# A change to a kernel

A Trainium2 kernel in raw Bass. Each change is traced through the code before it is run; then its result is given, and at the end why.

## The kernel

This version passes the check below. Parts that the changes do not touch are left out, as marked.

~~~python
from contextlib import ExitStack
import numpy as np
import concourse.bass as bass
from concourse import mybir
F32, F32R, F16, I32 = mybir.dt.float32, mybir.dt.float32r, mybir.dt.float16, mybir.dt.int32
ALU, ACT, AX = mybir.AluOpType, mybir.ActivationFunctionType, mybir.AxisListType
EPS = 1e-5
N, D, E, R, HEADS = 1250, 512, 40000, 4, 8
P = 128
T, NT = 10, 125
C = D // P
DH = D // HEADS
FF1, FFN = 2 * D, 1408
K1, KF = FF1 // P, FFN // P
GROUPS_PER_TILE, GW = 4, 32
# ... lines 16 to 18 left out
ROUND, HALF = 10, 5
# ... lines 20 to 24 left out
def program(nc, a, out):
# ... lines 26 to 28 left out
    with top:
        def sem(name):
            return top.enter_context(nc.semaphore(name))
        def tensors(stack):
            return lambda name, shape, dt=F32: stack.enter_context(nc.sbuf_tensor(name, shape, dt))
        bank = [top.enter_context(nc.psum_tensor(f"bank{i}", [P, 512], F32)) for i in range(8)]
        sb = tensors(top)
# ... lines 36 to 38 left out
        st = ExitStack()
        sb = tensors(st)
        ctxbd = sb("ctxbd", [P, 4, P])
        ksumbd = sb("ksumbd", [P, 4, P])
        st.close()
        sb = tensors(top)
# ... lines 45 to 52 left out
        st = ExitStack()
        sb = tensors(st)
        wrawA = [sb(f"wrawA{s}", [P, K1 * P]) for s in range(2)]
        tmpA = [sb(f"tmpA{s}", [P, CHW]) for s in range(2)]
        at = sb("at", [P, CHW])
# ... lines 58 to 64 stand in the diff
        qs = sb("qs", [P, 5, KF])
        low = ExitStack()
        sb = tensors(low)
        xn = sb("xn", [NT, T, D])
        qT = sb("qT", [P, C, N])
        st = ExitStack()
        sb = tensors(st)
        wstage = sb("wstage", [P, 3, C, D])
        ei = sb("ei", [P, 3, EB, P], I32)
# ... lines 74 to 77 left out
        gbi = sb("gbi", [P, G + 1], I32)
        tni = sb("tni", [P, EB], I32)
        tn = sb("tn", [P, EB])
        tnr = sb("tnr", [P, EB])
        ga = sb("ga", [P, G + 1])
        gv = sb("gv", [P, EB, 2, G + 1])
# ... lines 84 to 107 stand in the diff
        idx = sb("idx", [P, 2, HALF], I32)
        gb = sb("gb", [P, G + 1])
        bounds = sb("bounds", [1, 2 * (G + 1)], I32)
# ... lines 111 to 117 stand in the diff
        zero16 = sb("zero16", [P, D], F16)
        one16 = sb("one16", [P, 2], F16)
        ones = sb("ones", [P, 2])
# ... lines 121 to 124 left out
        rdeg = sb("rdeg", [NT, 1])
        st6 = sb("st6", [NT, 6])
        mv = sb("mv", [NT, 2])
        sd = sb("sd", [NT, 1])
        rs = sb("rs", [NT, 1])
        st.close()
        st = ExitStack()
        sb = tensors(st)
# ... lines 133 to 135 left out
        sb = tensors(up)
# ... lines 137 to 142 left out
        sb = tensors(st)
# ... lines 144 to 146 left out
        st = ExitStack()
        sb = tensors(st)
# ... lines 149 to 151 left out
        sb = tensors(up)
# ... lines 153 to 163 left out
        sb = tensors(st)
        whD, wlD = [sb("whD0", [P, KF * P], F32R)], [sb("wlD0", [P, KF * P], F32R)]
        outTD = sb("outTD", [P, N])
        whD.append(sb("whD1", [P, KF * P], F32R))
        wlD.append(sb("wlD1", [P, KF * P], F32R))
        wrawD = [wrawD0, sb("wrawD1", [P, KF * P])]
        wqD = [wqD0, sb("wqD1", [P, KF * P])]
        st.close()
# ... lines 172 to 175 left out
        def S(name):
            if name not in s:
                s[name] = sem(name)
            return s[name]
# ... lines 180 to 186 stand in the diff
            var_ready=1, sd_ready=1, x1_ready=1, soft_step=6, tail_step=7)
        def cur(name, i, k=1):
            return PER_TILE[name] * (i + 1) + k
        def prev(name, i):
            return PER_TILE[name] * (i + 1)
        def start_credit(eng, names):
            for n in names:
                eng.sem_inc(S(n), PER_TILE[n])
        def transposes(dst_bank, src_of, n, rows, cols, width):
            for c in range(n):
                last = nc.tensor.transpose(dst_bank[0:cols, c * width:c * width + rows], src_of(c), ident[0:rows, 0:rows])
            return last
        def bview(b, n, w):
            return b[:, 0:n * w].rearrange("p (c w) -> p c w", c=n)
        TS, QK, SPS, AGG, CTX = bank[1], (bank[2], bank[3]), bank[4], bank[5], (bank[6], bank[7])
        TP = bank[0]
        SUMT = (TS, bank[3], TS, TS)
        CNT = bank[0][:, 504:505]
        DEG = bank[0][0:NT, 506:508]
        MARK = bank[0][:, 508:509]
        CREDIT = 4
        PASS_COUNTS = dict(loaded=0) | {k: CREDIT for k in ("whi", "wlo", "mm", "wT", "quant", "outT", "backT", "backed", "used")}
        class Pass:
# ... lines 210 to 226 left out
            def cur(self, what, u, k=None):
                m = self.per[what]
                return u * m + (self.base[what] + (m if k is None else k))
            def prev(self, what, u):
                return u * self.per[what] + self.base[what]
# ... lines 232 to 241 left out
        TB = (bank[6], bank[7])
        XB = bank[3:6]
        MB = ((bank[0], bank[1], bank[2]), (bank[3], bank[4], bank[5]))
# ... lines 245 to 249 left out
        def f32(v):
            return v.bitcast(F32)
# ... lines 252 to 262 left out
        def _(sp):
            xv = x.rearrange("(t p) f -> p t f", p=NT)
            for h in range(2):
                ts = slice(h * T // 2, (h + 1) * T // 2)
                sp.dma_start(xn[0:112, ts, :], xv[0:112, ts, :]).then_inc(S(f"x_loaded{h}"), 16)
                sp.dma_start(xn[112:NT, ts, :], xv[112:NT, ts, :]).then_inc(S(f"x_loaded{h}"), 16)
            sp.wait_ge(S("epad"), 1)
            full = (EB - 1) * P
            rest = E // P - full
            for n, v in enumerate((src, dst, typ)):
                sp.dma_start(ei[:, n, 0:EB - 1, :], v[0:full * P].rearrange("(b t e) -> t b e", t=P, e=P)).then_inc(S("edges_loaded"), 16)
                sp.dma_start(ei[0:rest, n, EB - 1, :], v[full * P:(full + rest) * P].rearrange("(t e) -> t e", e=P)).then_inc(S("edges_loaded"), 16)
                sp.dma_start(ei[rest:rest + 1, n, EB - 1, 0:E % P], v[(full + rest) * P:E].rearrange("(t e) -> t e", t=1)).then_inc(S("edges_loaded"), 16)
            for n, m in enumerate(("q", "k", "v")):
                sp.dma_start(wstage[:, n, :, :], a["L0_mix_W" + m].rearrange("(b p) f -> p b f", p=P)).then_inc(S(f"w{m}_loaded"), 16)
            for n, v in (("bq", "L0_mix_bq"), ("bk", "L0_mix_bk"), ("bv", "L0_mix_bv"),
                         ("self_b", "L0_gnn_self_b"), ("ln1_w", "L0_gnn_ln1_w"), ("ln1_b", "L0_gnn_ln1_b")):
                sp.dma_start(bcast[n][:, :], a[v].rearrange("(o f) -> o f", o=1).broadcast_to([NT, D])).then_inc(S("biases_loaded"), 16)
            for r in range(R):
                sp.dma_start(relb[r * GW:(r + 1) * GW, :], a["L0_gnn_rel_b"][r:r + 1, :].broadcast_to([GW, D])).then_inc(S("biases_loaded"), 16)
            sp.dma_start(selfW[:, :, :], a["L0_gnn_self_W"].rearrange("(c p) f -> p c f", p=P)).then_inc(S("selfW_loaded"), 16)
            sp.dma_start(b1c[:, :], a["L0_gnn_b1"].rearrange("(c p) -> p c", p=P), allow_slow_non_contiguous=True).then_inc(S("biases_loaded"), 16)
            for h in range(2):
                ts = slice(h * T // 2, (h + 1) * T // 2)
                sp.wait_ge(S("xlo_ready"), (h + 1) * T // 2)
                sp.wait_ge(S("xhi_ready"), (h + 1) * T // 2)
                sp.dma_start(xg.rearrange("(t p) f -> p t f", p=NT)[:, ts, :], xgst[:, ts, :]).then_inc(xg_stored[h], 16)
            sp.wait_ge(S("wT_ps"), 3 * C)
            sp.wait_ge(S("bound_int"), 1)
            sp.wait_ge(S("edge_out"), 2)
            sp.wait_ge(S("consts_vec"), N_CONSTS)
            for k in range(2):
                sp.wait_ge(xg_stored[k], 16)
            for r in range(R):
                sp.wait_ge(S("group_done"), cur("group_done", 0, r + 1))
                sp.dma_start(relW[:, r * C:(r + 1) * C, :], a["L0_gnn_rel_W"][r].rearrange("(c p) f -> p c f", p=P)).then_inc(S("relW_loaded"), 16)
            def load(p, u, sl):
                sp.wait_ge(p.s(p.raw_free, sl), p.prev(p.raw_free, u))
# ... lines 301 to 303 left out
                sp.dma_start(dst_ap, p.src(u, sl)).then_inc(p.s("loaded", sl), 16)
            def load_pass(p):
                with sp.Fori(0, p.U) as u:
                    for sl in range(2):
# ... lines 308 to 313 stand in the diff
            sp.wait_ge(S("pair_ready"), W1.U)
            for sl in range(2):
                load(WP, 0, sl)
            for sl in range(2):
                sp.wait_ge(W2.s("wlo", sl), W2.cur("wlo", W2.U - 1))
            sp.dma_start(yx[0:112, :, :], xv[0:112, :, :]).then_inc(S("x_again"), 16)
            sp.dma_start(yx[112:NT, :, :], xv[112:NT, :, :]).then_inc(S("x_again"), 16)
            for sl in range(2):
                sp.wait_ge(W2.s("mm", sl), W2.cur("mm", W2.U - 1))
            for n in bcast2:
                sp.dma_start(bcast2[n][:, :], row("L0_mix_bp" if n == "bp" else "L0_gnn_" + n)).then_inc(S("bias2_loaded"), 16)
# ... lines 325 to 328 left out
            for sl in range(2):
                sp.wait_ge(GU.s("mm", sl), GU.cur("mm", GU.U - 1))
# ... lines 331 to 335 left out
            for o in range(2 * WD.U):
                sp.wait_ge(WD.s("backed", o % 2), WD.cur("backed", o // 2))
                sp.dma_start(ov[0:112, :, o * P:(o + 1) * P], yx[0:112, :, o * P:(o + 1) * P]).then_inc(S("out_stored"), 16)
                sp.dma_start(ov[112:NT, :, o * P:(o + 1) * P], yx[112:NT, :, o * P:(o + 1) * P]).then_inc(S("out_stored"), 16)
            sp.wait_ge(S("out_stored"), 16 * 4 * WD.U)
        @block.gpsimd
        def _(pool):
# ... lines 343 to 349 left out
            nc.gpsimd.iota(gbi[:, 0:G], pattern=[[NT, T], [GW, 4]], base=0, channel_multiplier=0).then_inc(S("consts_iota"), 1)
            nc.gpsimd.memset(gbi[:, G:G + 1], N).then_inc(S("consts_iota"), 1)
            nc.gpsimd.iota(tni[:, :], pattern=[[P, EB]], base=0, channel_multiplier=1).then_inc(S("consts_iota"), 1)
            nc.gpsimd.iota(ikey[:, :], pattern=[[KEY, R], [1, GW]], base=0, channel_multiplier=0).then_inc(S("consts_iota"), 1)
            nc.gpsimd.iota(gmi[:, :, :], pattern=[[-1, 4], [0, GW]], base=0, channel_multiplier=1).then_inc(S("consts_iota"), 1)
# ... lines 355 to 377 left out
            with pool.Fori(0, W1.U) as u:
                for sl in range(2):
                    for ch, (n0, n1) in enumerate(CH):
                        g = (bass.ds(2 * u + sl, 1), slice(n0, n1))
                        pool.wait_ge(S("phi"), 6 * u + (3 * sl + ch + 1))
                        G_.tensor_tensor(gl[:, g[0], g[1]].rearrange("p o n -> p (o n)"), tmpA[(3 * sl + ch) % 2][:, 0:n1 - n0],
                                         f32(gh[:, g[0], g[1]]).rearrange("p o n -> p (o n)"), ALU.subtract).then_inc(S("plo"), 1)
            pool.wait_ge(S("b2_loaded"), 16)
            pool.wait_ge(S("x1c_ps"), T)
            for t in range(T):
                G_.tensor_tensor(xn[:, t, :], xn[:, t, :], b2[:, :], ALU.add).then_inc(S("b2_added"), 1)
            for pr in range(C):
                pool.wait_ge(S("attn_hi"), pr + 1)
                G_.tensor_tensor(x1l[:, pr, :], qT[:, pr, :], f32(x1h[:, pr, :]), ALU.subtract).then_inc(S("attn_lo"), 1)
            pool.wait_ge(S("bias2_loaded"), 48)
            G_.tensor_tensor(bcast2["bp"][:, :], bcast2["bp"][:, :], bcast2["ln2_b"][:, :], ALU.add).then_inc(S("bias_sum"), 1)
            pool.wait_ge(S("bias_sum"), 1)
            def quantised(p, u, sl):
                pool.wait_ge(S("quant_step"), quant_at(p, u, sl, QSTEPS))
                w, wq = p.raw[sl][:, 0:p.K * P], p.q[sl][:, 0:p.K * P]
                G_.tensor_tensor(wq, wq, w, ALU.add).then_inc(p.s("quant", sl), 1)
            for t in range(T):
                pool.wait_ge(S("ln2_scaled"), t + 1)
                G_.tensor_tensor(xn[:, t, :], xn[:, t, :], bcast2["bp"][:, :], ALU.add).then_inc(S("ln2_ready"), 1)
            quantised(GU, 0, 0)
            quantised(GU, 0, 1)
            def gateup(u, last):
# ... lines 405 to 409 left out
                for ch, (n0, n1) in enumerate(CH):
                    pool.wait_ge(S("sil"), 3 * u + (ch + 1))
                    G_.tensor_tensor(hl[:, bass.ds(u, 1), n0:n1].rearrange("p o n -> p (o n)"), sg[ch][:, 0:n1 - n0],
                                     f32(hh[:, bass.ds(u, 1), n0:n1]).rearrange("p o n -> p (o n)"), ALU.subtract).then_inc(S("plo"), 1)
# ... lines 414 to 421 left out
        def _(act):
            start_credit(act, ["xs_ready", "xT_ready", "q_exp", "k_exp", "qT_saved", "S_saved", "ST_saved", "sd_ready"])
            pass_credit(act, ["whi", "outT", "used"])
            act.wait_ge(S("ln0_stats"), T + 1)
# ... lines 426 to 440 stand in the diff
                act.wait_ge(S("var_ready"), cur("var_ready", i))
                nc.scalar.activation(sd[:, :], mv[:, 1:2], ACT.Sqrt, bias=epsc[0:NT, 0:1]).then_inc(S("sd_ready"), 1)
            def tile(i, first):
                def save_S(j):
                    act.wait_ge(S("group_done"), cur("group_done", i, j + 1))
                    if j == 0:
                        act.wait_ge(S("cnt_ready"), prev("cnt_ready", i))
                    nc.scalar.copy(cntb[:, j:j + 1], CNT).then_inc(S("S_saved"), 1)
                    nc.scalar.activation(S_sb[:, j % 2, :], SPS[:, :], ACT.Copy, scale=1.0 / XSCALE).then_inc(S("S_saved"), 1)
                def save_ST(j):
                    act.wait_ge(S("ST_ps"), cur("ST_ps", i, j + 1))
                    nc.scalar.copy(ST[:, :, :, GW * j:GW * (j + 1)],
                                   SUMT[j][:, :].rearrange("p (c t d) -> p c t d", c=C, t=R)).then_inc(S("ST_saved"), 1)
                save_S(0)
# ... lines 455 to 460 stand in the diff
                save_ST(0)
                save_ST(1)
                if not first:
                    tail_sd(i - 1)
                save_S(2)
                act.wait_ge(S("q_shift"), cur("q_shift", i))
                nc.scalar.activation(qf[:, :], qf[:, :], ACT.Exp).then_inc(S("q_exp"), 1)
                act.wait_ge(S("k_shift"), cur("k_shift", i))
# ... lines 469 to 472 left out
                nc.scalar.copy(qT[:, :, bass.ds(i * NT, NT)], bview(TP, C, NT)).then_inc(S("qT_saved"), 1)
# ... lines 474 to 480 left out
            act.wait_ge(S("x1_ready"), cur("x1_ready", T - 1))
            act.wait_ge(S("ctx_bd_ready"), 1)
            act.wait_ge(S("rel_done"), cur("rel_done", T - 1))
            def weights_hi(p, u, sl):
                for ci, (k0, k1) in enumerate(p.chunks):
# ... lines 486 to 491 left out
                    if ci == 0:
                        act.wait_ge(p.s("mm", sl), p.prev("mm", u))
                    nc.scalar.copy(p.h[sl][:, k0 * P:k1 * P], source).then_inc(p.s("whi", sl), 1)
# ... lines 495 to 546 left out
            def attention_hi(u, sl):
# ... lines 548 to 551 left out
                nc.scalar.copy(x1h[:, 2 * u + sl, :], qT[:, 2 * u + sl, :]).then_inc(S("attn_hi"), 1)
# ... lines 553 to 558 left out
            def beside_chain(p, u, sl):
                if p is WP and (u, sl) == (0, 0):
                    act.wait_ge(S("ln2_rs"), 1)
                    for t in range(T):
                        nc.scalar.activation(xn[:, t, :], xn[:, t, :], ACT.Copy, scale=lnrs[:, t:t + 1]).then_inc(S("ln2_scaled"), 1)
            pair_operands(0)
            weights_hi(W1, 0, 0)
            for t in range(T):
                act.wait_ge(S("x1c_ps"), t + 1)
                nc.scalar.copy(x1h[:, :, t * NT:(t + 1) * NT], bview(XB[t % 3], C, NT)).then_inc(S("x1c_hi"), 1)
# ... lines 569 to 573 left out
            for t in range(T):
                act.wait_ge(S("n3c_ps"), t + 1)
                nc.scalar.copy(nh[:, :, t * NT:(t + 1) * NT], bview(XB[t % 3], C, NT)).then_inc(S("n3c_hi"), 1)
# ... lines 577 to 579 left out
        def _(pe):
            pe.sem_inc(S("attn_ps"), 3)
            start_credit(pe, ["xnT_ps", "q_ps", "k_ps", "v_ps", "self_ps", "qT_ps", "ctx_done", "group_done", "ST_ps", "rel_done"])
            pe.sem_inc(S("slots_used"), ROUND)
            pass_credit(pe, ["mm", "wT", "backT"])
            pe.wait_ge(S("consts_iota"), 1)
            def weights_T(n):
                pe.wait_ge(S(f"w{'qkv'[n]}_loaded"), 16)
                for c in range(C):
# ... lines 589 to 597 stand in the diff
            pe.wait_ge(S("bound_val"), N_BOUND)
            W2G = 2 * (G + 1)
# ... lines 600 to 605 stand in the diff
            for b in CTX:
# ... lines 607 to 612 stand in the diff
                for r in range(r0, r1):
                    for c in range(C):
                        nc.tensor.matmul(AGG[0:NT, :], ST[:, c, r, 0:NT], relW[:, r * C + c, :], start=r + c == 0, stop=False)
            def relation_biases(i):
                pe.wait_ge(S("A_ready"), cur("A_ready", i))
                av = A[:, :, :].rearrange("p g d -> p (g d)")[:, 0:NT]
                nc.tensor.matmul(AGG[0:NT, :], av, relb[:, :], start=False, stop=True)
                nc.tensor.matmul(DEG, av, ones[:, :], start=True, stop=True, skip_group_check=True).then_inc(S("rel_done"), 1)
            def tile(i, first):
                def neighbours(j):
                    lo = pe.value_load(bounds[0:1, bass.ds(i * 4 + j, 1)], min_val=0, max_val=ETILES)
                    hi = pe.value_load(bounds[0:1, bass.ds(i * 4 + (j + G + 1), 1)], min_val=0, max_val=ETILES)
                    pe.wait_ge(S("S_saved"), 2 * (i * 4 + j) + 8)
                    nc.tensor.matmul(SPS[:, :], zero16[:, 0:P], zero16[:, :], start=True, stop=False, skip_group_check=True)
# ... lines 627 to 633 stand in the diff
                    with pe.Fori(lo, hi, ROUND) as tb:
                        m = pe.snap(n, min_val=0, max_val=G * 33)
                        for h in range(2):
                            pe.wait_ge(S("oh_ready"), m * 2 + (h + 3))
                            for k in range(HALF):
                                slot = HALF * h + k
                                pe.wait_ge(gathered[slot], m * 16 + 16)
                                nc.tensor.matmul(SPS[:, :], oh[:, h, k, :], ring[:, slot, 0:D], start=False, stop=False, skip_group_check=True)
                                nc.tensor.matmul(SPS[:, :], oh[:, h, k, :], ring[:, slot, D:2 * D], start=False, stop=False, skip_group_check=True)
                                nc.tensor.matmul(CNT, oh[:, h, k, :], one16[:, 0:1], start=False, stop=False,
                                                 skip_group_check=True).then_inc(S("slots_used"), 1)
                        pe.reg_add(n, n, 1)
                    nc.tensor.matmul(MARK, zero16[:, 0:P], zero16[:, 0:1], start=False, stop=True,
                                     skip_group_check=True).then_inc(S("group_done"), 1)
# ... lines 648 to 657 stand in the diff
                neighbours(1)
                pe.wait_ge(S("S_saved"), 2 * (i * 4 + 1) + 10)
                pe.wait_ge(S("xs_ready"), cur("xs_ready", i))
# ... lines 661 to 687 stand in the diff
                    last = nc.tensor.matmul(CTX[pr // 2][:, 130 * (pr % 2):130 * (pr % 2) + 130], kf[:, pr * P:(pr + 1) * P], vf[:, pr, :],
                                            start=False, stop=True, skip_group_check=True)
                last.then_inc(S("ctx_done"), 1)
# ... lines 691 to 696 left out
            with pe.Fori(1, T) as i:
                pe.wait_ge(S("ST_saved"), prev("ST_saved", i))
# ... lines 699 to 702 left out
            def to_columns(name, ready, ch):
                t0 = 0 if ch == 0 else -(-CH[ch - 1][1] // NT)
                t1_ = -(-CH[ch][1] // NT)
                for t in range(t0, t1_):
# ... lines 707 to 710 left out
                    transposes(XB[t % 3], lambda c: xn[:, t, c * P:(c + 1) * P], C, NT, P, NT).then_inc(S(name + "_ps"), 1)
                for part in ("_hi", "_lo"):
                    pe.wait_ge(S(name + part), t1_)
            def weights_T2(p, u, sl, part, before=None):
# ... lines 715 to 719 left out
                for ci, (k0, k1) in list(enumerate(p.chunks))[2 * part:2 * part + 2]:
# ... lines 721 to 733 left out
                    last = transposes(TB[b % 2], lambda c: w[sl][:, (k0 + c) * P:(k0 + c + 1) * P], k1 - k0, P, P, P)
# ... lines 735 to 745 left out
            def products(p, u, sl, before=nothing, amid=nothing, after=nothing):
                for ch, (n0, n1) in enumerate(CH):
# ... lines 748 to 755 left out
                    for kc in range(p.K):
                        ws = slice(kc * P, (kc + 1) * P)
                        for wgt, mov in ((p.h, p.act[0]), (p.h, p.act[1]), (p.l, p.act[0])):
                            last = nc.tensor.matmul(MB[sl][ch][:, 0:w], wgt[sl][:, ws], mov[:, kc, n0:n1],
# ... lines 760 to 767 left out
            def back(p, u, sl, part, weights):
# ... lines 769 to 780 left out
                for q, (t0, t1_) in list(enumerate(BACK))[2 * part:2 * part + 2]:
                    for t in range(t0, t1_):
                        last = nc.tensor.transpose(TB[q % 2][0:NT, (t - t0) * P:(t - t0 + 1) * P],
# ... lines 784 to 817 left out
            def x1_tile_ready(t):
                pe.wait_ge(S("x1_ready"), cur("x1_ready", t))
                if t == 2:
                    pe.wait_ge(S("y_ready"), cur("y_ready", T - 1))
# ... lines 822 to 834 left out
            pe.wait_ge(S("v_biased"), cur("v_biased", T - 1))
# ... lines 836 to 839 left out
            run(GU, (WD, 0, 0), before_gu)
            chain(DOWN, {WD: before_wd})
# ... lines 842 to 848 stand in the diff
            dve.sem_inc(S("attn_full"), 1)
            dve.sem_inc(S("quant_step"), QSTEPS)
# ... lines 851 to 864 left out
            const(V.tensor_copy(gmask[:, :, :], gmi[:, :, :]))
            dve.wait_ge(S("consts_vec"), 7)
            for q in range(4):
                quad = gmask[GW * q:GW * (q + 1), :, :]
                last = V.tensor_scalar(quad, quad, float(GW * q), None, ALU.is_equal)
            const(last)
            dve.wait_ge(S("consts_mem"), 2)
            V.memset(bmask[0:DH, 0:DH], 1.0)
            const(V.memset(bmask[DH:P, DH:P], 1.0))
            V.memset(vf[:, :, P:130], 1.0)
            for t in range(T):
                if t % (T // 2) == 0:
                    dve.wait_ge(S(f"x_loaded{t // (T // 2)}"), 32)
                V.bn_stats(lnst[:, t, :], xn[:, t, :]).then_inc(S("ln0_stats"), 1)
            dve.wait_ge(S("ln0_stats"), T)
            for t in range(T):
                last = V.bn_aggr(lnmv[:, t, :], lnst[:, t, :])
            last.then_inc(S("ln0_stats"), 1)
            dve.wait_ge(S("edges_loaded"), 16 * 9)
            V.scalar_tensor_tensor(ekey[:, :, :], ei[:, 2, :, :], float(KEY), ei[:, 1, :, :], ALU.mult, ALU.add).then_inc(S("edge_prep"), 1)
# ... lines 885 to 894 left out
            bound(V.tensor_scalar(emin[:, :], emin[:, :], 1.0 - GW, None, ALU.add), False)
            bound(V.tensor_scalar(tnr[:, :], tn[:, :], -1.0, 400.0, ALU.mult, ALU.add))
            for b in range(EB):
                bound(V.tensor_scalar(ga[:, :], gb[:, :], emin[:, b:b + 1], None, ALU.is_ge))
                bound(V.scalar_tensor_tensor(ga[:, :], gb[:, :], emax[:, b:b + 1], ga[:, :], ALU.is_le, ALU.mult))
                bound(V.tensor_scalar(gv[:, b, 0, :], ga[:, :], tnr[:, b:b + 1], None, ALU.mult), False)
                bound(V.scalar_tensor_tensor(gv[:, b, 1, :], ga[:, :], tn[:, b:b + 1], ga[:, :], ALU.mult, ALU.add))
# ... lines 902 to 905 left out
            for t in range(T):
                V.tensor_scalar(xn[:, t, :], xn[:, t, :], lnmv[:, t, 0:1], lnrs[:, t:t + 1], ALU.subtract, ALU.mult).then_inc(S("xn_rows"), 1)
            dve.wait_ge(S("edge_T"), 1)
            V.tensor_copy(keyT[:, :], bank[4][:, 0:EB * P]).then_inc(S("edge_out"), 1)
            V.tensor_copy(srcT[:, :], bank[5][:, 0:EB * P]).then_inc(S("edge_out"), 1)
            dve.wait_ge(S("bound_T"), 1)
            V.reduce_max(gm[:, :], bank[6][0:2 * (G + 1), 0:EB * P], AX.X).then_inc(S("bound_max"), 1)
            dve.wait_ge(S("bound_T"), 2)
            V.tensor_scalar(gr[:, :], bank[7][0:1, 0:2 * (G + 1)], -1.0, 400.0, ALU.mult, ALU.add).then_inc(S("bound_row"), 1)
            dve.wait_ge(S("bound_row"), 1)
            V.tensor_scalar(bounds[:, 0:G + 1], gr[:, 0:G + 1], float(ETILES - 1), None, ALU.min)
            V.tensor_copy(bounds[:, G + 1:], bank[7][0:1, G + 1:2 * (G + 1)]).then_inc(S("bound_int"), 1)
            for t in range(T):
# ... lines 919 to 924 stand in the diff
                lo = dve.value_load(bounds[0:1, bass.ds(g, 1)], min_val=0, max_val=ETILES)
                hi = dve.value_load(bounds[0:1, bass.ds(g + (G + 1), 1)], min_val=0, max_val=ETILES)
                m = dve.snap(n, min_val=0, max_val=G * 33)
                dve.wait_ge(S("oh_ready"), m * 2 + 2)
                V.tensor_scalar(iotaG[:, :], iotaK[:, :], gb[:, bass.ds(g, 1)], None, ALU.add).then_inc(S("iotaG_ready"), 1)
                with dve.Fori(lo, hi, ROUND) as tb:
                    m = dve.snap(n, min_val=0, max_val=G * 33)
                    for h in range(2):
                        dve.wait_ge(S("slots_used"), m * ROUND + HALF * (h + 1))
                        dve.wait_ge(S("iotaG_ready"), g + 1)
                        V.tensor_tensor(oh[:, h, :, :], iotaG[:, :].rearrange("p (o c) -> p o c", o=1).broadcast_to([P, HALF, P]),
                                        keyT[:, bass.ds(tb + HALF * h, HALF)].rearrange("p (k o) -> p k o", o=1).broadcast_to([P, HALF, P]),
                                        ALU.is_equal).then_inc(S("oh_ready"), 1)
                    dve.reg_add(n, n, 1)
            dve.wait_ge(S("edge_out"), 2)
            dve.wait_ge(S("bound_int"), 1)
            for k in range(2):
                dve.wait_ge(xg_stored[k], 16)
            dve.wait_ge(S("wT_ps"), 3 * C)
            dve.wait_ge(S("biases_loaded"), 16 * 11)
            onehots(0)
            def heads(v):
                return v[:, :].rearrange("p (h e) -> p h e", h=HEADS)
            def over(v):
                return v[:, :].rearrange("p (h o) -> p h o", o=1).broadcast_to([NT, HEADS, DH])
            def tail(i):
                dve.wait_ge(S("rel_done"), cur("rel_done", i))
                V.tensor_scalar(rdeg[:, :], DEG[:, 0:1], 1.0, None, ALU.max).then_inc(S("tail_step"), 1)
# ... lines 953 to 972 stand in the diff
                    dve.wait_ge(S(name + "_ps"), cur(name + "_ps", i))
                    V.tensor_tensor(z[:, :], b[0:NT, :], bcast["b" + name][:, :], ALU.add).then_inc(S(name + "_biased"), 1)
# ... lines 975 to 977 left out
                    V.tensor_tensor(heads(z), heads(z), over(mx), ALU.subtract).then_inc(S(name + "_shift"), 1)
                def normed(name, z, sm, k):
# ... lines 980 to 984 left out
                    V.tensor_tensor(heads(z), heads(z), over(sm), ALU.mult).then_inc(S(name + "_soft"), 1)
                onehots(i * 4 + 1)
# ... lines 987 to 992 stand in the diff
                dve.wait_ge(S("ctx_done"), prev("ctx_done", i))
                shifted(QK[1], "k", kf, mxk, 2)
                normed("q", qf, smq, 3)
                normed("k", kf, smk, 5)
                onehots(i * 4 + 4)
                dve.wait_ge(S("v_ps"), cur("v_ps", i))
# ... lines 999 to 1004 stand in the diff
                dve.wait_ge(S("S_saved"), cur("S_saved", i, 8))
                V.transpose(cntT[:, :], cntb[:, :]).then_inc(S("cnt_ready"), 1)
                dve.wait_ge(S("cnt_ready"), cur("cnt_ready", i))
                V.tensor_tensor(A[:, :, :], gmask[:, :, :], cntT[:, :].rearrange("p (o d) -> p o d", o=1).broadcast_to([P, 4, GW]),
                                ALU.mult).then_inc(S("A_ready"), 1)
# ... lines 1010 to 1014 left out
            for pr in range(4):
                o = 130 * (pr % 2)
                V.tensor_tensor(ctxbd[:, pr, :], CTX[pr // 2][:, o:o + P], bmask[:, :], ALU.mult)
                last = V.tensor_scalar(ksumbd[:, pr, :], bmask[:, :], CTX[pr // 2][:, o + P:o + P + 1], None, ALU.mult)
            last.then_inc(S("ctx_bd_ready"), 1)
            def columns_lo(name, hi, lo, t):
                dve.wait_ge(S(name + "_hi"), t + 1)
                nodes = slice(t * NT, (t + 1) * NT)
                V.tensor_tensor(lo[:, :, nodes], bview(XB[t % 3], C, NT), f32(hi[:, :, nodes]), ALU.subtract).then_inc(S(name + "_lo"), 1)
            def weights_lo(p, u, sl):
                for ci, (k0, k1) in enumerate(p.chunks):
                    dve.wait_ge(p.s("whi", sl), p.cur("whi", u, ci + 1))
                    source = TB[tb_of(p, sl, ci)][:, 0:(k1 - k0) * P] if p.transposed else p.raw[sl][:, 0:p.K * P]
                    V.tensor_tensor(p.l[sl][:, k0 * P:k1 * P], source, f32(p.h[sl][:, k0 * P:k1 * P]), ALU.subtract).then_inc(p.s("wlo", sl), 1)
            def quantise(p, u, sl):
# ... lines 1030 to 1034 left out
                if not (isinstance(u, int) and u == 0):
                    dve.wait_ge(p.s("wT", sl), p.prev("wT", u))
# ... lines 1037 to 1040 left out
                V.tensor_scalar(qs[:, 1, 0:K], qs[:, 0, 0:K], 1.0 / P, EPS, ALU.mult, ALU.add).then_inc(step, 1)
                dve.wait_ge(step, at_step(2))
                for n, m in enumerate((0.5, -0.5, -1.0)):
                    V.tensor_scalar(qs[:, 2 + n, 0:K], qs[:, 1, 0:K], m, None, ALU.mult).then_inc(step, 1)
                dve.wait_ge(step, at_step(5))
                for k, g in groups:
                    last = V.tensor_scalar(wq[:, g], w[:, g], qs[:, 2, k:k + 1], None, ALU.is_gt)
                last.then_inc(step, 1)
                dve.wait_ge(step, at_step(6))
                for k, g in groups:
                    last = V.scalar_tensor_tensor(wq[:, g], w[:, g], qs[:, 3, k:k + 1], wq[:, g], ALU.is_lt, ALU.subtract)
                last.then_inc(step, 1)
                dve.wait_ge(step, at_step(7))
                for k, g in groups:
                    last = V.scalar_tensor_tensor(wq[:, g], wq[:, g], qs[:, 4, k:k + 1], w[:, g], ALU.mult, ALU.subtract)
# ... lines 1056 to 1196 left out
~~~

## The check

Each version is built for the chip and then run in the instruction-level simulator with its race detector on. The run must end, and the outputs must be finite and agree with the reference within bounds. A version can fail by a data race, a semaphore race, a deadlock, NaN or inf, wrong values, a read of memory that it has not written, or a refusal by the build. The simulator fills memory that was never written with NaN and refuses most reads of bytes that still belong to an earlier tile.

## Change 1, to the kernel above

~~~diff
--- before.py
+++ after.py
@@ -58,7 +58,9 @@
         b2 = sb("b2", [NT, D])
         st.close()
         st = ExitStack()
-        xgst = tensors(st)("xgst", [NT, T, 2 * D], F16)
+        sb = tensors(st)
+        wqkvl = [sb(f"wqkvl{c}", [P, 3, D], F32R) for c in range(C - 1)]
+        xs = sb("xs", [NT, D])
         st.close()
         sb = tensors(top)
         yx = sb("yx", [NT, T, D])
@@ -84,24 +86,27 @@
         gm = sb("gm", [2 * (G + 1), 1])
         gr = sb("gr", [1, 2 * (G + 1)])
         ikey = sb("ikey", [P, P], I32)
+        gmi = sb("gmi", [P, 4, GW], I32)
+        xgst = sb("xgst", [NT, T, 2 * D], F16)
         st.close()
         st = ExitStack()
         sb = tensors(st)
         ST = sb("ST", [P, C, R, P])
         S_sb = sb("S_sb", [P, 2, D])
         t1 = sb("t1", [NT, D])
-        y1 = sb("y1", [NT, D])
         qf = sb("qf", [NT, D])
         kf = sb("kf", [NT, D])
         relW = sb("relW", [P, R * C, D])
         vf = sb("vf", [NT, 4, 130])
-        wqkv = sb("wqkv", [P, C, 3, D])
+        wqkvh = sb("wqkvh", [P, C, 3, D], F32R)
+        wqkvl.append(sb("wqkvl3", [P, 3, D], F32R))
         selfW = sb("selfW", [P, C, D])
         ring = sb("ring", [P, ROUND, 2 * D], F16)
         bcast = {n: sb("b_" + n, [NT, D]) for n in ("bq", "bk", "bv", "self_b", "ln1_w", "ln1_b")}
         relb = sb("relb", [P, D])
-        xs = sb("xs", [NT, D])
         xT = sb("xT", [P, C, NT])
+        xTh = sb("xTh", [P, C, NT], F32R)
+        xTl = sb("xTl", [P, C, NT], F32R)
         oh = sb("oh", [P, 2, HALF, P], F16)
         keyT = sb("keyT", [P, EB * P])
         srcT = sb("srcT", [P, EB * P], I32)
@@ -111,7 +116,6 @@
         iotaK = sb("iotaK", [P, P])
         iotaG = sb("iotaG", [P, P])
         gmask = sb("gmask", [P, 4, GW])
-        gmi = sb("gmi", [P, 4, GW], I32)
         cntb = sb("cntb", [P, GW])
         cntT = sb("cntT", [P, GW])
         A = sb("A", [P, 4, GW])
@@ -180,7 +184,7 @@
         xg_stored = [S("xg_stored0"), S("xg_stored1")]
         gathered = [S(f"gathered{k}") for k in range(ROUND)]
         PER_TILE = dict(
-            xs_ready=1, xnT_ps=1, xT_ready=1, q_ps=1, k_ps=1, v_ps=1, self_ps=1,
+            xs_ready=1, xnT_ps=1, xT_ready=2, xTl_ready=1, q_ps=1, k_ps=1, v_ps=1, self_ps=1,
             q_biased=1, k_biased=1, v_biased=1, self_added=1, q_shift=1, k_shift=1, q_exp=1, k_exp=1,
             q_soft=1, k_soft=1, qT_ps=1, qT_saved=1, ctx_done=1,
             group_done=4, S_saved=8, ST_ps=4, ST_saved=4, cnt_ready=1, A_ready=1, rel_done=1, y_ready=1,
@@ -308,6 +312,8 @@
                         load(p, u, sl)
             def row(v):
                 return a[v].rearrange("(o f) -> o f", o=1).broadcast_to([NT, D])
+            sp.wait_ge(S("v_ps"), cur("v_ps", T - 1))
+            sp.wait_ge(S("rel_done"), cur("rel_done", T - 2))
             sp.dma_start(b2[:, :], row("L0_gnn_b2")).then_inc(S("b2_loaded"), 16)
             load_pass(W1)
             load_pass(W2)
@@ -426,15 +432,15 @@
             nc.scalar.activation(lnsd[:, :], lnmv[:, :, 1], ACT.Sqrt, bias=epsc[0:NT, 0:1]).then_inc(S("ln0_sd"), 1)
             def save_w(n, c):
                 act.wait_ge(S("wT_ps"), n * C + c + 1)
-                nc.scalar.copy(wqkv[:, c, n, :], bank[(n * C + c) % 4][:, :]).then_inc(S("wT_saved"), 1)
-            for n in range(2):
-                for c in range(C):
-                    save_w(n, c)
+                nc.scalar.copy(wqkvh[:, c, n, :], bank[(n * C + c) % 4][:, :]).then_inc(S("wT_saved"), 1)
+            for c in range(C):
+                save_w(0, c)
             for t in range(T):
                 act.wait_ge(S("xn_rows"), t + 1)
                 nc.scalar.activation(xgst[:, t, 0:D], xn[:, t, :], ACT.Identity, scale=XSCALE).then_inc(S("xhi_ready"), 1)
-            for c in range(C):
-                save_w(2, c)
+            for n in range(1, 3):
+                for c in range(C):
+                    save_w(n, c)
             def copy_rows(t):
                 nc.scalar.copy(xs[:, :], xn[:, bass.ds(t, 1), :].rearrange("p o f -> p (o f)")).then_inc(S("xs_ready"), 1)
             def tail_sd(i):
@@ -455,6 +461,8 @@
                 save_S(1)
                 act.wait_ge(S("xnT_ps"), cur("xnT_ps", i))
                 act.wait_ge(S("self_ps"), prev("self_ps", i))
+                act.wait_ge(S("v_ps"), prev("v_ps", i))
+                nc.scalar.copy(xTh[:, :, :], bview(TP, C, NT)).then_inc(S("xT_ready"), 1)
                 nc.scalar.copy(xT[:, :, :], bview(TP, C, NT)).then_inc(S("xT_ready"), 1)
                 if not first:
                     act.wait_ge(S("rel_done"), cur("rel_done", i - 1))
@@ -589,9 +597,9 @@
                     k = n * C + c
                     if k >= 4:
                         pe.wait_ge(S("wT_saved"), k - 3)
+                        pe.wait_ge(S("wTl_saved"), k - 3)
                     transposes(bank[k % 4], lambda b: wstage[:, n, b, c * P:(c + 1) * P], C, P, P, P).then_inc(S("wT_ps"), 1)
             weights_T(0)
-            weights_T(1)
             pe.wait_ge(S("edge_prep"), 2)
             transposes(bank[4], lambda b: ekey[:, b, :], EB, P, P, P)
             transposes(bank[5], lambda b: esrc[:, b, :], EB, P, P, P).then_inc(S("edge_T"), 1)
@@ -600,6 +608,7 @@
             transposes(bank[6], lambda b: gv[:, b, :, :].rearrange("p a g -> p (a g)"), EB, P, W2G, P).then_inc(S("bound_T"), 1)
             pe.wait_ge(S("bound_max"), 1)
             nc.tensor.transpose(bank[7][0:1, 0:W2G], gm[:, 0:1], ident[0:W2G, 0:W2G]).then_inc(S("bound_T"), 1)
+            weights_T(1)
             weights_T(2)
             pe.wait_ge(S("consts_vec"), N_CONSTS)
             pe.wait_ge(S("bound_int"), 1)
@@ -607,6 +616,7 @@
                 nc.tensor.matmul(b[:, :], zero16[:, 0:P], zero16[:, :], start=True, stop=True, skip_group_check=True)
             pe.wait_ge(S("edge_out"), 2)
             pe.wait_ge(S("wT_saved"), 3 * C)
+            pe.wait_ge(S("wTl_saved"), 3 * C)
             n = pe.alloc_register("agg_round")
             pe.reg_mov(n, 0)
             def relations(i, r0, r1):
@@ -627,7 +637,8 @@
                     if j == 0:
                         pe.wait_ge(S("qT_saved"), prev("qT_saved", i))
                     if j == 2:
-                        pe.wait_ge(S("xT_ready"), cur("xT_ready", i))
+                        pe.wait_ge(S("xT_ready"), cur("xT_ready", i, 2))
+                        pe.wait_ge(S("xTl_ready"), cur("xTl_ready", i))
                         if not first:
                             pe.wait_ge(S("y_ready"), cur("y_ready", i - 1))
                     nc.tensor.matmul(CNT, zero16[:, 0:P], zero16[:, 0:1], start=True, stop=False, skip_group_check=True)
@@ -648,10 +659,15 @@
                 def sums_T(j):
                     pe.wait_ge(S("S_saved"), 2 * (i * 4 + j) + 10)
                     transposes(SUMT[j], lambda c: S_sb[:, j % 2, c * P:(c + 1) * P], C, P, P, P).then_inc(S("ST_ps"), 1)
-                def project(b, w, name):
+                def project(b, n, name):
                     for c in range(C):
-                        last = nc.tensor.matmul(b[0:NT, :], xT[:, c, :], w(c), start=c == 0, stop=c == C - 1)
+                        for k, (xp, w) in enumerate(((xTh, wqkvh[:, c, n, :]), (xTl, wqkvh[:, c, n, :]), (xTh, wqkvl[c][:, n, :]))):
+                            last = nc.tensor.matmul(b[0:NT, :], xp[:, c, :], w, start=c + k == 0, stop=c == C - 1 and k == 2)
                     last.then_inc(S(name), 1)
+                def project_self(b):
+                    for c in range(C):
+                        last = nc.tensor.matmul(b[0:NT, :], xT[:, c, :], selfW[:, c, :], start=c == 0, stop=c == C - 1)
+                    last.then_inc(S("self_ps"), 1)
                 neighbours(0)
                 if not first:
                     relations(i - 1, 0, R // 2)
@@ -661,27 +677,29 @@
                 transposes(TP, lambda c: xs[:, c * P:(c + 1) * P], C, NT, P, NT).then_inc(S("xnT_ps"), 1)
                 if not first:
                     relations(i - 1, R // 2, R)
-                    pe.wait_ge(S("xT_ready"), cur("xT_ready", i))
+                    pe.wait_ge(S("xT_ready"), cur("xT_ready", i, 2))
+                    pe.wait_ge(S("xTl_ready"), cur("xTl_ready", i))
                     relation_biases(i - 1)
                 pe.wait_ge(S("ST_saved"), prev("ST_saved", i))
                 sums_T(0)
                 pe.wait_ge(S("self_added"), prev("self_added", i))
                 sums_T(1)
                 neighbours(2)
-                pe.wait_ge(S("xT_ready"), cur("xT_ready", i))
+                pe.wait_ge(S("xT_ready"), cur("xT_ready", i, 2))
+                pe.wait_ge(S("xTl_ready"), cur("xTl_ready", i))
                 pe.wait_ge(S("v_biased"), prev("v_biased", i))
-                project(QK[0], lambda c: wqkv[:, c, 0, :], "q_ps")
+                project(QK[0], 0, "q_ps")
                 pe.wait_ge(S("ST_saved"), cur("ST_saved", i, 2))
-                project(QK[1], lambda c: wqkv[:, c, 1, :], "k_ps")
+                project(QK[1], 1, "k_ps")
                 sums_T(2)
                 neighbours(3)
                 pe.wait_ge(S("q_biased"), cur("q_biased", i))
-                project(QK[0], lambda c: wqkv[:, c, 2, :], "v_ps")
+                project(QK[0], 2, "v_ps")
                 pe.wait_ge(S("q_soft"), cur("q_soft", i))
                 pe.wait_ge(S("S_saved"), 2 * (i * 4 + 3) + 10)
                 transposes(TP, lambda c: qf[:, c * P:(c + 1) * P], C, NT, P, NT).then_inc(S("qT_ps"), 1)
                 pe.wait_ge(S("k_biased"), cur("k_biased", i))
-                project(QK[1], lambda c: selfW[:, c, :], "self_ps")
+                project_self(QK[1])
                 pe.wait_ge(S("k_soft"), cur("k_soft", i))
                 pe.wait_ge(S("v_biased"), cur("v_biased", i))
                 for pr in range(4):
@@ -842,7 +860,7 @@
         @block.vector
         def _(dve):
             V = nc.vector
-            start_credit(dve, ["q_biased", "k_biased", "v_biased", "self_added", "q_shift", "k_shift", "q_soft", "k_soft",
+            start_credit(dve, ["xTl_ready", "q_biased", "k_biased", "v_biased", "self_added", "q_shift", "k_shift", "q_soft", "k_soft",
                                "cnt_ready", "A_ready", "y_ready", "var_ready", "x1_ready", "soft_step", "tail_step"])
             dve.sem_inc(S("oh_ready"), 2)
             dve.sem_inc(S("attn_nd"), 1)
@@ -919,6 +937,11 @@
                 dve.wait_ge(S("xhi_ready"), t + 1)
                 V.scalar_tensor_tensor(xgst[:, t, D:2 * D], xn[:, t, :], XSCALE, xgst[:, t, 0:D],
                                        ALU.mult, ALU.subtract).then_inc(S("xlo_ready"), 1)
+            for n in range(3):
+                for c in range(C):
+                    dve.wait_ge(S("wT_saved"), n * C + c + 1)
+                    V.tensor_tensor(wqkvl[c][:, n, :], bank[(n * C + c) % 4][:, :], f32(wqkvh[:, c, n, :]),
+                                    ALU.subtract).then_inc(S("wTl_saved"), 1)
             n = dve.alloc_register("onehot_round")
             dve.reg_mov(n, 0)
             def onehots(g):
@@ -953,20 +976,20 @@
                 dve.wait_ge(S("tail_step"), cur("tail_step", i, 2))
                 V.reciprocal(rdeg[:, :], rdeg[:, :]).then_inc(S("tail_step"), 1)
                 dve.wait_ge(S("tail_step"), cur("tail_step", i, 3))
-                V.scalar_tensor_tensor(y1[:, :], AGG[0:NT, :], rdeg[:, 0:1], t1[:, :], ALU.mult, ALU.add).then_inc(S("y_ready"), 1)
+                V.scalar_tensor_tensor(t1[:, :], AGG[0:NT, :], rdeg[:, 0:1], t1[:, :], ALU.mult, ALU.add).then_inc(S("y_ready"), 1)
                 dve.wait_ge(S("y_ready"), cur("y_ready", i))
-                V.bn_stats(st6[:, :], y1[:, :]).then_inc(S("tail_step"), 1)
+                V.bn_stats(st6[:, :], t1[:, :]).then_inc(S("tail_step"), 1)
                 dve.wait_ge(S("tail_step"), cur("tail_step", i, 4))
                 dve.sem_inc(S("dve_passed"), 1)
                 V.bn_aggr(mv[:, :], st6[:, :]).then_inc(S("var_ready"), 1)
                 dve.wait_ge(S("sd_ready"), cur("sd_ready", i))
                 V.reciprocal(rs[:, :], sd[:, :]).then_inc(S("tail_step"), 1)
                 dve.wait_ge(S("tail_step"), cur("tail_step", i, 5))
-                V.tensor_scalar(y1[:, :], y1[:, :], mv[:, 0:1], rs[:, 0:1], ALU.subtract, ALU.mult).then_inc(S("tail_step"), 1)
+                V.tensor_scalar(t1[:, :], t1[:, :], mv[:, 0:1], rs[:, 0:1], ALU.subtract, ALU.mult).then_inc(S("tail_step"), 1)
                 dve.wait_ge(S("tail_step"), cur("tail_step", i, 6))
-                V.tensor_tensor(y1[:, :], y1[:, :], bcast["ln1_w"][:, :], ALU.mult).then_inc(S("tail_step"), 1)
+                V.tensor_tensor(t1[:, :], t1[:, :], bcast["ln1_w"][:, :], ALU.mult).then_inc(S("tail_step"), 1)
                 dve.wait_ge(S("tail_step"), cur("tail_step", i, 7))
-                V.tensor_tensor(xn[:, bass.ds(i, 1), :].rearrange("p o f -> p (o f)"), y1[:, :], bcast["ln1_b"][:, :],
+                V.tensor_tensor(xn[:, bass.ds(i, 1), :].rearrange("p o f -> p (o f)"), t1[:, :], bcast["ln1_b"][:, :],
                                 ALU.add).then_inc(S("x1_ready"), 1)
             def tile(i, first):
                 def shifted(b, name, z, mx, k):
@@ -987,6 +1010,9 @@
                 onehots(i * 4 + 2)
                 if not first:
                     tail(i - 1)
+                dve.wait_ge(S("v_ps"), prev("v_ps", i))
+                dve.wait_ge(S("xT_ready"), cur("xT_ready", i, 1))
+                V.tensor_tensor(xTl[:, :, :], bview(TP, C, NT), f32(xTh[:, :, :]), ALU.subtract).then_inc(S("xTl_ready"), 1)
                 onehots(i * 4 + 3)
                 dve.wait_ge(S("qT_ps"), prev("qT_ps", i))
                 shifted(QK[0], "q", qf, mxq, 1)
@@ -999,6 +1025,8 @@
                 V.tensor_tensor(vf[:, :, 0:P], QK[0][0:NT, :].rearrange("p (a b) -> p a b", a=4),
                                 bcast["bv"][:, :].rearrange("p (a b) -> p a b", a=4), ALU.add).then_inc(S("v_biased"), 1)
                 dve.wait_ge(S("self_ps"), cur("self_ps", i))
+                if not first:
+                    dve.wait_ge(S("x1_ready"), cur("x1_ready", i - 1))
                 V.tensor_tensor(t1[:, :], QK[1][0:NT, :], bcast["self_b"][:, :], ALU.add).then_inc(S("self_added"), 1)
                 dve.wait_ge(S("self_added"), cur("self_added", i))
                 V.tensor_tensor(t1[:, :], t1[:, :], xn[:, bass.ds(i, 1), :].rearrange("p o f -> p (o f)"), ALU.add).then_inc(S("tail_step"), 1)
~~~

### Trace

1. Hunks in order.
- `xgst` leaves the slot under `yx`. `wqkvl[0..2]` (3 × 6144 B) and `xs` (2048 B) take it.
- `gmi` and `xgst` go to the end of the preparation stack. `y1` is removed, `wqkv` becomes `wqkvh` in F32R, and `wqkvl3`, `xTh` and `xTl` are new.
- `xT_ready` becomes 2 per tile, and `xTl_ready=1` is new.
- SP waits on `v_ps` and `rel_done` before `b2`.
- ACT saves weights 0, then the `xgst` high halves, then weights 1 and 2. Each tile makes `xTh` and `xT` from `TP` (bank 0).
- PE's `weights_T` also waits on `wTl_saved`, and `weights_T(1)` moves behind `bound_T`. Waits on `xTl_ready` are added, projections become three products per c, and `project_self` is separate.
- DVE gets credit for `xTl_ready`, a `wqkvl` loop, `t1` in place of `y1`, the `xTl` subtraction, and a wait on `x1_ready` before `t1`.

2. Does the space under `yx` fit? `yx` is 10·512·4 = 20480 B per partition. The new group is 18432 + 2048 = 20480 B, an exact match. SP loads `yx` only after W2's last `wlo` and, earlier, `v_ps` for tile T-1, so the last weight reads are over. `xs` is last read by tile T-1's transposes, which precede `v_ps` on PE. That reuse closes.

3. Operand rules. `wqkvl[c][:, n, :]` takes one PSUM input (`bank[k % 4]`) and one SBUF input on VectorE. The Trainium skill's PSUM page allows at most one PSUM tensor input there, and this has one. The `xTl` subtraction has the same form with `TP`. The products pair F32R with F32R, and each writes 512 fp32 columns, one bank. `start` is true only for c + k = 0 and `stop` only for c = 3, k = 2, so 12 matmuls form one group.

4. Can the preparation deadlock? `weights_T(0)`, k = 0..3, has no saved waits. PE then supplies `edge_T` and both `bound_T` steps before k = 4 waits `wTl_saved` ≥ 1. DVE gets through the bounds, then the `xgst` low halves. These need `xhi_ready`, which ACT gives after `save_w(0, c)`, fed by `wT_ps` 1..4. DVE then makes `wTl_saved` = 1 from bank 0, and PE continues. At k = 11 PE needs 8 of both counts, and all are produced by earlier k. No cycle stands here.

5. Does the moved `xgst` overlap live bytes? EB is 3 (312 - 256 = 56 rest rows). Printed preparation sizes:
- `wstage` 24576, `ei` 4608, `gbi` 164, three small ones 36, `ga` 164, `gv` 984, `gm` 4, `gr` 328, `ikey` 512, `gmi` 512, together 31888.
- Lines 74 to 77 are left out, so this is a lower bound. `xgst` then ends at 52368 or later.

The new stack has `ST` 8192, `S_sb` 4096, `t1`, `qf` and `kf` 6144, `relW` 32768, so `vf` starts at 51200. `V.memset(vf[:, :, P:130], 1.0)` runs before `xgst` is written. The ones for a = 0 lie at 51712, for a = 1 at 52232. With nothing in the hidden lines, `xgst` spans 31888 to 52368 and covers both. Rows copied by ACT and DVE therefore replace ones that the context matmul reads. This fault is met only when a context is formed. With two [P, EB, P] tensors hidden there, `xgst` would also reach into `wqkvh`, which ACT fills early. A race between `save_w(1, 0)` and SP's store of `xgst` would then be possible. Its extent rests on unprinted lines.

6. Tile 0 on PE, first trip. `cur(name, i)` for a count of 1 per tile is i + 2, with a start credit of 1. `neighbours(0)` and `neighbours(1)` run, then the `xs` transposes into `TP`. ACT waits `xnT_ps` and writes `xTh`, then `xT`: `xT_ready` goes 2, 3, 4. DVE waits `cur("xT_ready", 0, 1)` = 3, makes `xTl`, and `xTl_ready` becomes 2. PE needs `xT_ready` 4 and `xTl_ready` 2 before `neighbours(2)` overwrites bank 0 through `CNT`. DVE skips `tail` because `first` holds. Tile 0 gets through this section.

7. Tile 1, same section. DVE's printed order is:
- `onehots(i * 4 + 2)`
- `if not first: tail(i - 1)`
- `dve.wait_ge(S("v_ps"), prev("v_ps", i))`, the `xT_ready` wait, then the `xTl` subtraction with `xTl_ready`.

`tail(0)` opens with `dve.wait_ge(S("rel_done"), cur("rel_done", 0))`, value 2. The credit gives 1, so one real increment is required.

8. Who gives that increment? Only `relation_biases(i)`, by `.then_inc(S("rel_done"), 1)` on its DEG matmul. PE's tile 1 now reads: `relations(0, R // 2, R)`, wait `xT_ready` ≥ 6, `pe.wait_ge(S("xTl_ready"), cur("xTl_ready", i))`, then `relation_biases(i - 1)`. The `xTl_ready` value wanted is 3, and after tile 0 it is 2.

9. Could 3 come from anywhere else? Credit is given once, and the subtraction is the only printed increment. In tile 1 that stands behind `tail(0)` on DVE's own queue. So PE waits `xTl_ready` 3 before giving `rel_done` 2, while DVE waits `rel_done` 2 before giving `xTl_ready` 3. Could PE have issued relation 0's biases in tile 0? Its only call in `tile` is under `if not first`, for i - 1. Lines 691 to 696 are left out, but a preceding call for tile 0 would disturb the per-tile count and the still missing second half of `relations(0, ...)`.

10. Does ACT break the ring? It supplies both `xT_ready` steps without `rel_done`, and afterwards waits `rel_done` itself. It joins the waiting. Before the change PE waited only for ACT's copy here, so DVE's `tail` could be released. The added wait makes the cycle.

11. Remaining places. Writing `t1` in the tail is guarded by `x1_ready` before the next `self_added` write, and `tail(i - 1)` comes earlier on DVE. SP's `rel_done` wait for T-2 is reached only if the tiles advance. `xTh` is rewritten after `v_ps` of the previous tile, its last reader.

12. Ranking. The `xgst` overlap damages `vf` values, and a race in the preparation is possible but depends on unseen sizes. The PE/DVE cycle in tile 1 needs no timing and occurs on every schedule, before any output exists. The forecast is a deadlock: PE holding at `xTl_ready` 3, DVE at `rel_done` 2.

Verdict before the run: it deadlocks (chance of passing: 3 in 100).

### Result

The version failed with a data race.

~~~text
RaceCondition: Single-core race (core 0)
WRITE(xgst) without proper synchronization with prior op WRITE(wqkvh) which is Activation instruction #2, but this WRITE is only synchronized with Activation instructions through #1.
Prior Instruction I-562 : ACT TensorCopy wait:S[wT_ps]>=1 out=[dt.float32r@wqkvh_set:[[6144, 128], [1, 512]]] in=[dt.float32@bank0_set:[[512, 128], [1, 512]]]  update:S[wT_saved]++1
Current Instruction I-588 : ACT Activation wait:S[xn_rows]>=10 out=[dt.float16@xgst_set+9216:[[10240, 125], [1, 512]]] in=[dt.float32@xn_set+4608:[[5120, 125], [1, 512]], 0, 1024, 0] func=ActivationFunctionType.Identity  update:S[xhi_ready]++1
~~~

## Trying a fix

Step 5 found the overlap. I-562 is `save_w(0, 0)` and I-588 the t = 9 high half, both on ACT. One repair seats `vf` and `wqkvh` beyond `xgst`, behind the later-written `xT`, `xTh`, `xTl`. Steps 7 to 9 found the remaining cycle; the subtraction moves before `tail`.

~~~diff
--- before.py
+++ after.py
@@ -98,4 +98,7 @@
         kf = sb("kf", [NT, D])
         relW = sb("relW", [P, R * C, D])
+        xT = sb("xT", [P, C, NT])
+        xTh = sb("xTh", [P, C, NT], F32R)
+        xTl = sb("xTl", [P, C, NT], F32R)
         vf = sb("vf", [NT, 4, 130])
         wqkvh = sb("wqkvh", [P, C, 3, D], F32R)
@@ -105,7 +108,4 @@
         bcast = {n: sb("b_" + n, [NT, D]) for n in ("bq", "bk", "bv", "self_b", "ln1_w", "ln1_b")}
         relb = sb("relb", [P, D])
-        xT = sb("xT", [P, C, NT])
-        xTh = sb("xTh", [P, C, NT], F32R)
-        xTl = sb("xTl", [P, C, NT], F32R)
         oh = sb("oh", [P, 2, HALF, P], F16)
         keyT = sb("keyT", [P, EB * P])
@@ -442,4 +442,6 @@
                 for c in range(C):
                     save_w(n, c)
+            for k in range(2):
+                act.wait_ge(xg_stored[k], 16)
             def copy_rows(t):
                 nc.scalar.copy(xs[:, :], xn[:, bass.ds(t, 1), :].rearrange("p o f -> p (o f)")).then_inc(S("xs_ready"), 1)
@@ -1009,9 +1011,9 @@
                 onehots(i * 4 + 1)
                 onehots(i * 4 + 2)
-                if not first:
-                    tail(i - 1)
                 dve.wait_ge(S("v_ps"), prev("v_ps", i))
                 dve.wait_ge(S("xT_ready"), cur("xT_ready", i, 1))
                 V.tensor_tensor(xTl[:, :, :], bview(TP, C, NT), f32(xTh[:, :, :]), ALU.subtract).then_inc(S("xTl_ready"), 1)
+                if not first:
+                    tail(i - 1)
                 onehots(i * 4 + 3)
                 dve.wait_ge(S("qT_ps"), prev("qT_ps", i))
~~~

Three tensors of 2000 B move `vf` to 57200 B or later. The silent t = 8 write suggests that `xgst` ends by 56352 B. ACT and DVE now both wait for `xg_stored` before writing the three. PE gets `xTl_ready` without `tail`. The space total hardly changes. The remaining risk is a later stack, partly unprinted, whose overlay meets the shifted tensors; a pass is more likely than not. Chance of passing: 68 in 100.

The patched version failed with a data race.

~~~text
PsumBankConflict: PSUM bank conflict (core 0): DVE READ(bank0) and the earlier Activation READ(bank0) both use PSUM bank 0, partitions 0-31, and nothing orders them: the earlier instruction is Activation instruction #30 and engine DVE is only synchronized with Activation instructions through #29. Two engines may not access one 2048-byte PSUM bank within the same 32-partition quadrant at the same time, reads included and whether or not their bytes overlap (here partitions 0-127 on Activation and 0-127 on DVE): the bank is one single-ported RAM per partition and the hardware does not arbitrate. On trn2 the NEFF runs to completion and NRT reports TRAINIUM_NC_ERROR_TYPE_PSUM_COLLISION (NRT_EXEC_COMPLETED_WITH_ERR, code 1004), a colliding read can return corrupted data and a colliding Activation or DVE write is mostly dropped; measured for every pairing of a PE write, an Activation read or write and a DVE read or write in one block, clean across quadrants and across banks. Order the two with a semaphore wait, or put them on different banks. (neuron-cc's scheduler fences such pairs, in a p
~~~

### A second try, on top of the first

The overlap of `xgst` and `wqkvh` is no longer reported; another fault that it hid now shows. The message, cut at its end, sets a DVE read of bank 0 against Activation read #30, with DVE synchronized through #29. Counted from `save_w(0, 0)` as #2, twelve `save_w` copies and ten `xgst` rows reach #23, and `xs` is likely #24. Two `save_S` calls take #25 to #28, so `xTh` is #29 and `xT` #30. Both read `TP`. The change lets DVE subtract from `TP` at `cur("xT_ready", i, 1)`, which is the `xTh` copy alone. One repair orders that read after the second copy; count 2 does so. The printed `wqkvl` loop already waits for its bank's only Activation copy.

~~~diff
--- before.py
+++ after.py
@@ -1012,5 +1012,5 @@
                 onehots(i * 4 + 2)
                 dve.wait_ge(S("v_ps"), prev("v_ps", i))
-                dve.wait_ge(S("xT_ready"), cur("xT_ready", i, 1))
+                dve.wait_ge(S("xT_ready"), cur("xT_ready", i, 2))
                 V.tensor_tensor(xTl[:, :, :], bview(TP, C, NT), f32(xTh[:, :, :]), ALU.subtract).then_inc(S("xTl_ready"), 1)
                 if not first:
~~~

ACT issues the two copies one after the other with no wait between them, so count 2 adds no cycle, and DVE then reads bank 0 alone. `DEG` and the next `CNT` writes wait for `xTl_ready`, and `neighbours(2)` of a later tile waits for `y_ready`, after the `DEG` read. The run stopped early in tile 0, so the reordered tail and the later stacks over the shifted tensors remain untested. Chance of passing: 72 in 100.

The patched version passed the check.

The run confirms the patched version in the simulator; it was not run on a chip. The patch cures the faults. The bank 0 reads no longer overlap, and `tail(i - 1)` now follows the subtraction. No run tested the added `xg_stored` waits on ACT, or that move, alone. "its bank's only Activation copy" is false: in the preparation `save_w` copies each of banks 0 to 3 three times, and the loop waits for copy k, which suffices. That `vf` and `wqkvh` now lie beyond `xgst` is reckoned from the message and the silent t = 8 write, because lines 74 to 77 are left out.

## Why change 1 failed

On bytes that two stacks share, every write of the new stack must be ordered after the last use of the old one; the message shows that two writes of one engine count too. Here ACT writes `wqkvh` first and the t = 9 high half of `xgst` over it. Before the change `xgst` lay under `yx`, away from the query weights. A chip would be harmed: even in program order the fp16 rows replace saved query weights.

The second fault has a rule of its own. The Trainium skill's PSUM page lets no two engines use one bank and 32-partition quadrant at once, two reads included: colliding reads mostly get wrong data. Before the change ACT alone read `TP` there. Both copies are on one queue, but a wait that the first satisfies says nothing of the second.

The trace in hindsight. Step 5 reached the overlap but left it: "A race between `save_w(1, 0)` and SP's store of `xgst` would then be possible." It never paired ACT's own earlier `save_w(0, c)` writes with its later `xgst` writes. The `ekey` and `esrc` accesses show [P, EB, P] tensors used in the same preparation; if the left-out lines 74 to 77 hold them, they are enough to carry `xgst` past 53280.

Step 12 then ranked the tile 1 cycle first, although the overlap is met in the preparation, before any tile. "Before any output exists" does not make it earliest.

The cycle of steps 7 to 10 holds in the printed code; no run reached it. The patched version keeps PE's wait and moves the subtraction ahead of `tail`. Step 5's lost ones in `vf` were real too; there `vf` lies beyond `xgst`.

Step 6 listed both copies and DVE's wait for 3, but did not ask which engine still reads bank 0 at that count. Its "Tile 0 gets through this section." holds for the waits, not for the bank. Step 11 passed over it as well.

To carry over. When a buffer moves to the end of a stack whose space the next stack reuses, add up both stacks and compare every early write to the new tensors with every use of that buffer on the same bytes, same-engine pairs included. Where a second engine starts to read a PSUM bank, order it with every access of another engine to the same bank and 32-partition quadrant, reads too. Rank faults by where the program meets them.
